# A change to a kernel

A Trainium2 kernel in raw Bass. Each change is traced through the code before it is run; then its result is given, and at the end why.

## The inputs

From the reference program:

~~~python
kernel_name = 'mk_xattn_ffn_d2_seqx_r4_cd0e2e'
~~~

The reference program's inputs, by name, type and shape:

~~~text
x: float32 [16, 256, 256]
itok_S_0_31: int32 [256]
ctx_1024: float32 [16, 256, 256]
mask_1x1xSxS2_fk1: float32 [1, 1, 256, 256]
L0_ffn_w_red: float32 [256, 16]
L0_ffn_wg: float32 [8, 16]
L0_ffn_W1: float32 [8, 256, 512]
L0_ffn_b1: float32 [8, 512]
L0_ffn_W2: float32 [8, 512, 256]
L0_ffn_b2: float32 [8, 256]
L1_xattn_Wq: float32 [256, 256]
L1_xattn_bq: float32 [256]
L1_xattn_Wk: float32 [256, 256]
L1_xattn_bk: float32 [256]
L1_xattn_Wv: float32 [256, 256]
L1_xattn_bv: float32 [256]
L1_xattn_Wo: float32 [256, 256]
L1_xattn_bo: float32 [256]
L1_ffn_gate_w: float32 [1024, 256]
L1_ffn_up_w: float32 [1024, 256]
L1_ffn_down_w: float32 [256, 1024]
L1_ffn_s_in: float32 [1]
L1_ffn_s_in_down: float32 [1]
~~~

## The kernel

This version passes the check below. Parts that the changes do not touch are left out, as marked.

~~~python
from contextlib import ExitStack
import numpy as np
import concourse.bass as bass
from concourse import mybir
ALU = mybir.AluOpType
ACT = mybir.ActivationFunctionType
AX = mybir.AxisListType
F32 = mybir.dt.float32
BF16 = mybir.dt.bfloat16
F16 = mybir.dt.float16
I32 = mybir.dt.int32
I16 = mybir.dt.int16
U32 = mybir.dt.uint32
P = 128
EPS = 1e-5
FAR = 1.0e6
FP4_MAX, FP8_MAX, BLOCK = 6.0, 448.0, 16
FP8_TINY = 2.0 ** -9
FP8_NORM = 2.0 ** -6
FINE = 2.0 ** -14
GRID = 1.5 * 2.0 ** 32
# ... lines 22 to 24 left out
class Steps:
    def __init__(self, eng, sem):
        self.eng, self.sem, self.n, self.i, self.per, self.start = eng, sem, 0, None, 0, 0
    def enter(self, i, per):
        self.i, self.per, self.start = i, per, self.n
    def leave(self, times):
        assert self.n - self.start == self.per, (self.n - self.start, self.per)
        self.n = self.start + self.per * times
        self.i = None
    def put(self, ins):
        ins.then_inc(self.sem, 1)
        self.n += 1
        return self.n
    def need(self, n=None):
        n = self.n if n is None else n
        self.eng.wait_ge(self.sem, n if self.i is None else self.i * self.per + n)
    def link(self, ins):
        self.put(ins)
        self.need()
def two_layers_kernel(nc, x, itok, ctxT, ctxO, mask, w_redT, wgT, W1, b1, W2, b2,
                      WqT, bq, WkT, bk, WvT, bv, bvc, WoT, bo, gate_w, up_w, down_w, s_in, s_in_down, out):
    NT, D = x.shape
    NB, S = ctxT.shape[1], ctxT.shape[3]
    DC = D // P
# ... lines 49 to 62 left out
    C_LG, C_MR, C_ID = D, D + E2, D + E2 + 2
    R2 = NT + P
    NSL = -(-((NT + E2 * (P - 1)) // P) // 8) * 8
# ... lines 66 to 72 stand in the diff
    FF = gate_w.shape[1] * P
    FT = FF // P
    KW = 64
# ... lines 76 to 81 left out
    with es:
        def sb(name, shape, dt=F32, stack=es):
            return stack.enter_context(nc.sbuf_tensor(name, shape, dt))
# ... lines 85 to 88 left out
        bank = [es.enter_context(nc.psum_tensor(f"bank{i}", [P, 512], F32)) for i in range(2)]
# ... lines 90 to 93 left out
        identb = sb("identb", [P, P], BF16)
        ones = sb("ones", [P, P])
        before = sb("before", [P, P])
# ... lines 97 to 205 left out
        ec = ExitStack()
        X2 = sb("X2", [P, NXT, D], F32, ec)
        st2 = sb("st2", [P, NXT, 6], F32, ec)
        mv2 = sb("mv2", [P, NXT, 2], F32, ec)
        sd2 = sb("sd2", [P, NXT], F32, ec)
        rs2 = sb("rs2", [P, NXT], F32, ec)
        nm2 = sb("nm2", [P, NXT], F32, ec)
        gmx = sb("gmx", [P, 12], F32, ec)
        wraw = sb("wraw", [P, 3, FT * D], F32, ec)
        gT = sb("gT", [P, DC, FF], BF16, ec)
# ... lines 216 to 221 stand in the diff
        ctxo = sb("ctxo", [P, D], F32, ec2)
        ctxoT = sb("ctxoT", [P, DC, P], F32, ec2)
        fo = sb("fo", [P, D], F32, ec2)
# ... lines 225 to 228 left out
        V = sb("V", [P, 2, NH * VW], F32, eg)
# ... lines 230 to 240 left out
        nS = [sb(f"nS{h}", [P, NH, KW], F32, en) for h in range(2)]
        nM = [sb(f"nM{h}", [P, NH], F32, en) for h in range(2)]
# ... lines 243 to 245 left out
        ec2.close()
        NQ = 2 * FF
        hh = [sb(f"hh{h}", [P, NQ], F32, ec) for h in range(2)]
# ... lines 249 to 256 stand in the diff
        xqT = sb("xqT", [P, 4, DC, P], BF16, ec)
        hqT = sb("hqT", [P, 2, FT, P], BF16, ec)
        yo = sb("yo", [P, 2, 2, D], F32, ec)
        ec.close()
# ... lines 261 to 263 left out
        NBX, NBH = 4 * D // BLOCK, 2 * NQ // BLOCK
# ... lines 265 to 271 left out
        def top(a):
            return a.bitcast(BF16).rearrange("p (n t) -> p n t", t=2)[:, :, 1]
# ... lines 274 to 302 left out
        n_kc, n_va, n_bo, n_subv = s_cke, s_cve, s_wo, s_sub
        n_S, n_add, n_max, n_sub, n_exp, n_pT, n_pTe, n_pv = [sem(n) for n in ("n_S", "n_add", "n_max", "n_sub", "n_exp", "n_pT", "n_pTe", "n_pv")]
        n_cn, n_cT, n_cTe, n_wo, n_fin = [sem(n) for n in ("n_cn", "n_cT", "n_cTe", "n_wo", "n_fin")]
        s_wl, s_wmx, s_war, s_wq, s_wT, s_wTe = [sem(n) for n in ("s_wl", "s_wmx", "s_war", "s_wq", "s_wT", "s_wTe")]
# ... lines 307 to 309 left out
        s_h, s_gs, s_nm2, s_x4 = sem("s_h"), sem("s_gs"), sem("s_nm2"), sem("s_x4")
# ... lines 311 to 317 left out
        def _(sp):
            def load_expert(e):
                sp.dma_start(W1s[:, bass.ds(e, 1)], W1[:, bass.ds(e, 1)]).then_inc(s_w, 16)
                sp.dma_start(W2s[:, bass.ds(e, 1)], W2[:, bass.ds(e, 1)]).then_inc(s_w, 16)
# ... lines 322 to 332 left out
            sp.dma_start(b1s[:], b1.rearrange("e h -> (e h)").partition_broadcast(P).rearrange("p (e h) -> p e h", e=E2)).then_inc(s_w, 16)
            sp.dma_start(b2s[:], b2.rearrange("e h -> (e h)").partition_broadcast(P).rearrange("p (e h) -> p e h", e=E2)).then_inc(s_w, 16)
# ... lines 335 to 349 left out
            for e in range(0, E2, 2):
                r = sp.value_load(zi[0:1, e:e + 1], min_val=0, max_val=E2 * R2)
                sp.dma_start(rows_d[bass.ds(r, P), :], zeros[:]).then_inc(s_zd, 16)
# ... lines 353 to 357 left out
            def load_group(g, h):
                for u in range(4):
                    r = sp.value_load(b_row[0:1, bass.ds(g * 4 + u, 1)], min_val=0, max_val=E2 * R2)
                    sp.dma_start(row[h][:, u, :], rows_d[bass.ds(r, P), :]).then_inc(s_ld[h], 16)
# ... lines 362 to 375 left out
            sp.dma_start(gmx[:, 6:7], s_in.partition_broadcast(P)).then_inc(s_wl, 16)
            sp.dma_start(gmx[:, 7:8], s_in_down.partition_broadcast(P)).then_inc(s_wl, 16)
            for n, w in enumerate((gate_w, up_w, down_w)):
                sp.dma_start(wraw[:, n, :], w.rearrange("p t d -> p (t d)")).then_inc(s_wl, 16)
# ... lines 380 to 387 left out
        def _(pool):
# ... lines 389 to 421 left out
            def gather(g):
                pool.sem_inc(s_idle, 1)
                for u in range(count1(g)):
                    pool.indirect_dma_start(xg[g % NXG][:, u, :], None, x,
                                            bass.IndirectOffsetOnAxis(ap=idxu[:, 4 * g + u:4 * g + u + 1], axis=0)).then_inc(s_gath[g % NXG], 16)
            def scatter(g):
                pool.wait_ge(s_pos, g + 1)
                pool.sem_inc(s_idle, 1)
# ... lines 430 to 443 left out
            with pool.Fori(0, NG2 // 2) as i:
                for h in range(2):
                    for u in range(4):
                        pool.wait_ge(s_x2, i * 8 + (h * 4 + u + 1))
                        pool.sem_inc(s_idle, 1)
# ... lines 449 to 453 left out
                pool.wait_ge(s_sc2[h], 64 * (NG2 // 2))
            pool.memset(mv2[:], 0.0)
            pool.memset(X2[:, 0:1, :], 0.0)
# ... lines 457 to 462 stand in the diff
                    st.link(pool.memset(nVB[h][0:KW, :, VW - 1], 1.0))
                    st.link(pool.memset(nVB[h][KW:2 * KW, :, 2 * VW - 1], 1.0))
                    pool.sem_inc(s_kbz, 1)
                def context(b):
                    pool.tensor_copy(nCB[:], ctxs[:, bass.ds(b, 2), :, S - KW:S].rearrange("p b c s -> p c b s")).then_inc(n_cb, 1)
                def subtract(b, q):
                    pool.wait_ge(n_max, b * 2 + (q + 1))
                    pool.sem_inc(s_idle, 1)
                    for m in range(POOLED):
                        ins = pool.tensor_scalar(nS[q][:, m, :], nS[q][:, m, :], nM[q][:, m:m + 1], None, ALU.subtract)
                    ins.then_inc(n_sub, 1)
                def batch(b, p=None):
                    subtract(b, 0)
                    if p is not None:
                        pool.wait_ge(n_kv, p)
                        context(b + 3)
                    subtract(b, 1)
                context(0)
# ... lines 481 to 489 stand in the diff
                pool.sem_inc(s_cv, 1)
                with pool.Fori(0, NB) as b:
# ... lines 492 to 499 stand in the diff
            act.wait_ge(s_const, N_CONST)
            act.activation(tscr[:], epsc[:], ACT.Sqrt)
            act.wait_ge(s_pe0, 2)
            act.activation(rnorm[:, 0, :], bank[7][:, 0:E2], ACT.Sqrt).then_inc(s_sq0, 1)
            act.wait_ge(s_gw, 1)
            for c in range(DC):
                ins = act.copy(ctxs[:, 0:NB, c, S:S + E2], gwp[:, c, 0:E2].unsqueeze(1).broadcast_to([P, NB, E2]))
            ins.then_inc(s_gwc, 1)
            for b in range(2):
                act.wait_ge(s_ge1, b + 1)
                act.copy(gexT[:, b, :], bank[4 + b]).then_inc(s_get, 1)
# ... lines 511 to 541 left out
            for e in range(1, E2, 2):
                r = act.value_load(zi[0:1, e:e + 1], min_val=0, max_val=E2 * R2)
                act.dma_start(rows_d[bass.ds(r, P), :], zeros[:]).then_inc(s_zd, 16)
            act.activation(tscr[:], tscr[:], ACT.Gelu)
            def scores_rows(g, h):
                act.wait_ge(s_dl, g + 1)
                act.activation(th[:], dl[:], ACT.Tanh, scale=0.5).then_inc(s_th, 1)
                for p in range(2):
                    act.wait_ge(s_tb, g * 2 + (p + 1))
                    act.copy(xt[h][:, 2 * p:2 * p + 2].rearrange("p u c t -> p (u c t)"), bank[p][:]).then_inc(s_xtb, 1)
            scores_rows(0, 0)
            with act.Fori(0, NG2 // 2) as i:
                for h in range(2):
# ... lines 555 to 558 left out
                    def hidden_out(u):
                        act.wait_ge(s_ht, g * 4 + (u + 1))
                        act.copy(hidT[:, u % 2].rearrange("p c t -> p (c t)"), bank[4 + u % 2][:]).then_inc(s_hte, 1)
# ... lines 562 to 572 left out
            act.wait_ge(s_cst, 1)
            act.activation(sd2[:, 0:5], mv2[:, 0:5, 1], ACT.Sqrt, bias=epsc[:, 0:1]).then_inc(s_csd, 1)
            def other_rows():
# ... lines 576 to 581 stand in the diff
            act.wait_ge(s_flag, 1)
            narrow = act.value_load(flag[0:1, 0:1], min_val=0, max_val=1)
            with act.If(narrow == 1):
                def rows_norm(bt):
                    act.wait_ge(n_ct, bt)
                    for q in range(2):
                        t = bt * 2 + (q + 1)
                        act.activation(xn3[:, q, :], X2[:, bass.ds(t, 1), :].rearrange("p o d -> p (o d)"), ACT.Identity,
                                       bias=nm2[:, bass.ds(t, 1)], scale=rs2[:, bass.ds(t, 1)]).then_inc(n_xn, 1)
                def rows_out(bt):
                    act.wait_ge(n_ct, bt + 1)
                    act.copy(xt3[:].rearrange("p c s -> p (c s)"), bank[6][:]).then_inc(n_xt, 1)
# ... lines 594 to 599 left out
                def values_out(b, q):
                    act.wait_ge(n_cT, b * 2 + (q + 1))
                    act.copy(ctxoT[:].rearrange("p c q -> p (c q)"), bank[0][:, 0:DC * P]).then_inc(n_cTe, 1)
                def exps(b, q):
                    for k in (1, 0):
                        act.wait_ge((n_sub, n_subv)[k], b * 2 + (q + 1))
# ... lines 606 to 608 left out
                def probs_out(b, q):
                    act.wait_ge(n_pT, b * 2 + (q + 1))
                    act.copy(nPT[q][:], turned).then_inc(n_pTe, 1)
# ... lines 612 to 618 left out
                def context_out(b, h, first=False):
                    if not first:
                        act.wait_ge(n_pv, b * 2 - 2)
                    V4 = bank[1][KW * h:KW * h + KW, D:2 * D].rearrange("p (n t w) -> p n t w", t=2, w=HD)
                    for t in range(2):
                        ins = act.copy(nVB[h][KW * t:KW * t + KW, :, VW * t:VW * t + HD], V4[:, :, t, :])
                    ins.then_inc(n_va, 1)
                def batch(b, h, first=False, second=False, p=None, last=False, end=False):
# ... lines 627 to 632 stand in the diff
                            rows_norm(b + 2)
                    if not end:
# ... lines 635 to 644 stand in the diff
                        keys_out(p)
                    if not end:
                        exps(b, 1)
# ... lines 648 to 671 left out
            with act.Else():
                other_rows()
                with act.Fori(0, NB) as b:
                    act.wait_ge(s_ct, b + 1)
                    act.copy(xt3[:].rearrange("p c s -> p (c s)"), bank[0][:]).then_inc(s_cxt, 1)
# ... lines 677 to 680 left out
                    for j in range(2 * NC4):
# ... lines 682 to 684 left out
                        for k in range(2):
                            ins = act.copy(pt[:, 4 * k:4 * k + 4, :].rearrange("p k q -> p (k q)"), bank[5 + k][:])
                        ins.then_inc(s_pTe, 1)
                        if j % NC4 == NC4 - 1:
# ... lines 689 to 694 stand in the diff
            act.activation(tscr[:], tscr[:], ACT.Silu)
            def rows_norm(g):
                for u in range(4):
                    t = g * 4 + (u + 1)
                    ins = act.activation(x4[:, u, :], X2[:, bass.ds(t, 1), :].rearrange("p o d -> p (o d)"), ACT.Identity,
                                         bias=nm2[:, bass.ds(t, 1)], scale=rs2[:, bass.ds(t, 1)])
                ins.then_inc(s_x4, 1)
                act.wait_ge(s_x4, g + 1)
                act.activation(absx, top(x4[:].rearrange("p u d -> p (u d)")), ACT.Abs).then_inc(s_ax, 1)
            def rows_half(g):
                act.wait_ge(s_vx, g + 1)
# ... lines 706 to 717 stand in the diff
            def silu(t, u, first=False):
                for k in range(2):
# ... lines 720 to 722 left out
                    act.activation(sil[:, u % 2, k * 512:(k + 1) * 512], bank[2 + k][:], ACT.Silu,
                                   scale=gmx[:, 8:9]).then_inc(s_sil, 1)
# ... lines 725 to 728 left out
            def hidden_half(g, p):
                act.wait_ge(s_vh, g * 2 + (p + 1))
                act.mul(hf[p][:], top(wraw[:, p, :]), ABOVE).then_inc(s_fh, 1)
            act.wait_ge(s_gs, 1)
# ... lines 733 to 735 left out
            for u in range(4):
                silu(u, u, first=u < 2)
# ... lines 738 to 747 stand in the diff
            def group(i, first=False, last=False):
                t = i * 4 + 4
# ... lines 750 to 780 left out
        def _(pe):
# ... lines 782 to 917 left out
            pe.transpose(bank[6][0:8, 0:P], bound[:], ident[:]).then_inc(s_bndT, 1)
            pe.wait_ge(s_bnd, 2)
# ... lines 920 to 925 stand in the diff
                    if not first:
                        pe.wait_ge(n_qe, bt)
# ... lines 928 to 931 left out
                def keys_values(p, first=False):
                    pe.wait_ge(n_cb, p + 1)
                    if not first:
                        pe.wait_ge(n_va, p * 2)
# ... lines 936 to 965 left out
                def probs_in(b, q, last=False):
                    pe.wait_ge(n_exp, b * 2 + (q + 1))
                    pe.wait_ge(n_add, b * 2 + (q + 1 if last else q + 2))
# ... lines 969 to 973 left out
                def weigh(b, h, q, first=False):
                    pe.wait_ge(n_pTe, b * 2 + (q + 1))
                    if q == 0:
                        pe.wait_ge(n_va, b + 1)
# ... lines 978 to 997 left out
                    ins.then_inc(n_wo, 1)
                def batch(b, h, first=False, p=None, last=False, end=False):
# ... lines 1000 to 1013 stand in the diff
                        project_turn(b - 1, 1)
                    if not last and not end and b is not NB - 2:
# ... lines 1016 to 1023 stand in the diff
                        weigh(b, h, 0, first=first)
                keys_values(0, first=True)
                rows_in(0, first=True)
                queries(0)
                for c in range(DC):
                    ins = pe.matmul(bank[7][:, 0:D], bvcS[:, c:c + 1].broadcast_to([P, P]), WoS[:, c, :], start=c == 0, stop=c == DC - 1)
# ... lines 1030 to 1041 left out
            with pe.Else():
                with pe.Fori(0, NB) as b:
# ... lines 1044 to 1079 left out
                    for j in range(2 * NC4):
# ... lines 1081 to 1099 left out
                        if c == NC4 - 1:
# ... lines 1101 to 1103 left out
                            ins.then_inc(s_cT, 1)
                            pe.wait_ge(s_cTe, b * 2 + (q + 1))
                            for k in range(DC):
# ... lines 1107 to 1124 stand in the diff
                    for c in range(DC):
                        ins = pe.transpose(bank[0][:].bitcast(BF16)[:, (u * DC + c) * P:(u * DC + c + 1) * P],
                                           xq[:, u, c * P:(c + 1) * P], identb[:])
# ... lines 1128 to 1136 left out
            def up(t, u, first=False):
                for k in range(2):
                    if not first:
                        pe.wait_ge(s_h, 2 * t + (k - 1))
                    for c in range(DC):
                        ins = pe.matmul(bank[4 + k][:], xqT[:, u, c, :], uT[:, c, k * 512:(k + 1) * 512],
                                        start=c == 0, stop=c == DC - 1)
                    ins.then_inc(s_um, 1)
            x_in(0)
            pe.wait_ge(s_xqe, 1)
# ... lines 1147 to 1159 stand in the diff
                    ins = pe.transpose(bank[(6, 0, 6, 6)[u]][:].bitcast(BF16)[:, c * P:(c + 1) * P],
                                       hq[u // 2][:, ((u % 2) * FT + c) * P:((u % 2) * FT + c + 1) * P], identb[:])
                ins.then_inc(s_hT, 1)
# ... lines 1163 to 1199 left out
        def _(v):
            st = Steps(v, s_v)
            tt, ts, red = v.tensor_tensor, v.tensor_scalar, v.tensor_reduce
            def bc(ap, n):
                return ap.unsqueeze(2).broadcast_to([ap.shape[0], ap.shape[1], n])
# ... lines 1205 to 1213 left out
            tt(ohs[:], bm(iota_c[:, 0:E1], 2), bc(itf[:], E1), ALU.is_equal).then_inc(s_dv0, 1)
# ... lines 1215 to 1218 left out
            ts(wredT_s[:], wredT_s[:], wmean[:, 1:2], None, ALU.subtract).then_inc(s_cen, 1)
# ... lines 1220 to 1273 left out
            def stats1(g):
# ... lines 1275 to 1278 left out
                v.sem_inc(s_idle, 1)
# ... lines 1280 to 1292 left out
            def row_stats(g):
# ... lines 1294 to 1298 left out
                v.sem_inc(s_idle, 1)
# ... lines 1300 to 1305 left out
            def choice(g):
# ... lines 1307 to 1310 left out
                v.sem_inc(s_idle, 1)
# ... lines 1312 to 1314 left out
                v.sem_inc(s_idle, 1)
# ... lines 1316 to 1320 left out
                tt(ohb[:, 0:m], oh[:, 0:m], bc(valid[:, 4 * g:4 * g + m], E2), ALU.mult).then_inc(s_oh, 1)
# ... lines 1322 to 1382 left out
            def next_rows(g, h, idx):
# ... lines 1384 to 1386 left out
                tt(dl[:], R[:, :, C_LG:C_LG + E2], bc(lmx[:], E2), ALU.subtract).then_inc(s_dl, 1)
                for u in range(4):
                    ts(xn0[:, u, :], R[:, u, 0:D], R[:, u, C_MR:C_MR + 1], R[:, u, C_MR + 1:C_MR + 2],
                       ALU.subtract, ALU.mult).then_inc(s_xb, 1)
            def next_scores(g, h):
# ... lines 1392 to 1402 left out
                v.sem_inc(s_idle, 1)
# ... lines 1404 to 1440 left out
            red(bound[:, 2:3], boundc[:], AX.X, ALU.max).then_inc(s_bnd, 1)
            v.drain().then_inc(s_bdone, 1)
            v.wait_ge(s_bndT, 1)
            red(boundm[:], bank[6][0:8, 0:P], AX.X, ALU.max).then_inc(s_bnd, 1)
# ... lines 1445 to 1457 left out
            def all_rows(done):
                v.sem_inc(s_idle, 1)
                for t in range(1, NTILE + 1):
                    ins = v.bn_aggr(mv2[:, t, :], st2[:, t, :])
                ins.then_inc(done, 1)
            v.wait_ge(s_bdone, 3)
            v.wait_ge(s_kbz, 1)
            def some_stats(k, steps):
                v.wait_ge(s_cx[k], 16)
                v.sem_inc(s_idle, 1)
# ... lines 1468 to 1470 left out
                v.sem_inc(s_idle, 1)
# ... lines 1472 to 1474 left out
            def inverse_rows(part, steps):
                v.wait_ge(s_csd, part + 1)
                r = (slice(0, 5), slice(5, NXT))[part]
                steps.link(v.reciprocal(rs2[:, r], sd2[:, r]))
                v.scalar_tensor_tensor(nm2[:, r], mv2[:, r, 0], -1.0, rs2[:, r], ALU.mult, ALU.mult).then_inc(s_nm2, 1)
            some_stats(0, st)
            def normed(out_, t):
                src = X2[:, bass.ds(t + 1, 1), :].rearrange("p o d -> p (o d)")
                if len(out_.shape) == 3:
                    src = src.rearrange("p (b k) -> p b k", k=BLOCK)
# ... lines 1485 to 1495 stand in the diff
                def keys_in(p, b, h):
                    v.wait_ge(n_kc, p + 1)
                    tt(nKB[h][:].rearrange("p c (t s) -> p c t s", t=2), nK[:, :, h, :].unsqueeze(2).broadcast_to([P, DC, 2, KW]),
                       own2[:].unsqueeze(1).unsqueeze(3).broadcast_to([P, DC, 2, KW]), ALU.mult).then_inc(n_kb, 1)
                def masked(b, q):
# ... lines 1501 to 1512 stand in the diff
                    stn.link(v.reciprocal(rsum[:], O3[:, :, HD]))
                    tt(nC[q][:].rearrange("p (h w) -> p h w", w=HD), O3[:, :, 0:HD], bc(rsum[:], HD),
                       ALU.mult).then_inc(n_cn, 1)
                def add_rows(b, q):
                    v.wait_ge(n_wo, b * 2 + (q + 1))
                    stn.link(tt(fo[:], bank[0][:, D:2 * D], boS[:], ALU.add))
                    xr = X2[:, bass.ds(b * 2 + (q + 1), 1), :].rearrange("p o d -> p (o d)")
                    tt(xr, fo[:], xr, ALU.add).then_inc(n_fin, 1)
                def new_stats(b, q):
                    v.wait_ge(n_fin, b * 2 + (q + 2))
                    return v.bn_stats(st2[:, bass.ds(b * 2 + (q + 1), 1), :].rearrange("p o w -> p (o w)"),
                                      X2[:, bass.ds(b * 2 + (q + 1), 1), :].rearrange("p o d -> p (o d)"))
# ... lines 1525 to 1531 left out
                masked(0, 0)
                shift(0, 0)
                for k in range(3, 6):
                    some_stats(k, stn)
                keys_in(0, 1, 1)
                masked(0, 1)
                shift(0, 1)
# ... lines 1539 to 1570 stand in the diff
                    divide(b, q)
                    add_rows(b, q)
                    ins = new_stats(b, q)
                stn.link(ins)
                all_rows(s_dst)
            with v.Else():
                stg = Steps(v, s_vg)
# ... lines 1578 to 1581 left out
                with v.Fori(0, NB) as b:
# ... lines 1583 to 1585 left out
                    for n in range(DC):
                        v.wait_ge(s_ck, b * DC + (n + 1))
                        v.scalar_tensor_tensor(KB[:, n, :].rearrange("p (h s) -> p h s", h=HG), bm(bank[1 + n][:, 0:S], HG),
                                               bkS[:, n:n + 1], bc(ownh[:], S), ALU.add, ALU.mult).then_inc(s_cke, 1)
# ... lines 1590 to 1593 left out
                    for j in range(2 * NC4):
# ... lines 1595 to 1604 left out
                        tt(sm[:, j % 2], sm[:, j % 2], bc(nm[:, j % 2, :], S), ALU.subtract).then_inc(s_sub, 1)
                        if c == NC4 - 1:
                            v.wait_ge(s_pv, b * 8 + (j + 1))
                            O3 = bank[7][:, 0:NH * VW].rearrange("p (h w) -> p h w", w=VW)
                            stg.link(v.reciprocal(rsum[:], O3[:, :, HD]))
                            tt(ctxo[:].rearrange("p (h w) -> p h w", w=HD), O3[:, :, 0:HD], bc(rsum[:], HD), ALU.mult).then_inc(s_cn, 1)
                            v.wait_ge(s_wo, b * 2 + (q + 1))
                            stg.link(tt(fo[:], bank[1][:, 0:D], boS[:], ALU.add))
# ... lines 1613 to 1619 stand in the diff
                stg.link(ins)
                all_rows(s_dst)
            v.drain().then_inc(s_cdone, 1)
            v.wait_ge(s_cdone, 4)
            v.wait_ge(s_dsd, 1)
# ... lines 1625 to 1700 stand in the diff
                n = BLOCK // 2
                a = a.rearrange("p (t k b) -> p t k b", t=t, k=BLOCK)
# ... lines 1703 to 1731 left out
            def hidden_scaled(p):
                tt(blocks(wraw[:, p, :], 2), blocks(hh[p][:], 2), each_block(inv4[:, pair_c[p]], 2), ALU.mult).then_inc(s_vh, 1)
# ... lines 1734 to 1743 left out
            def hidden_quantised(p):
                tt(blocks(hq[p][:], 2), blocks(hf[p][:], 2), each_block(scb[:, pair_c[p]], 2), ALU.mult).then_inc(s_hq, 1)
            def product(t, u):
                for k in range(2):
                    v.wait_ge(s_sil, 2 * t + (k + 1))
                    v.wait_ge(s_um, 2 * t + (k + 1))
                    o = (u % 2) * FF + k * 512
                    v.scalar_tensor_tensor(hh[u // 2][:, o:o + 512], bank[4 + k][:], gmx[:, 11:12],
                                           sil[:, u % 2, k * 512:(k + 1) * 512], ALU.mult, ALU.mult).then_inc(s_h, 1)
            def results(g, ks=(0, 1)):
                for k in ks:
                    v.wait_ge(s_dn, g * 4 + (2 * k + 2))
                    v.wait_ge(s_out[k], g * 16 + 16)
                    v.scalar_tensor_tensor(yo[:, k], bank[(1, 7)[k]][:].rearrange("p (t d) -> p t d", t=2), gmx[:, 10:11],
                                           X2[:, bass.ds(g * 4 + (2 * k + 1), 2), :], ALU.mult, ALU.add).then_inc(s_y, 2)
            def group(g, later):
# ... lines 1760 to 1780 left out
                product(t + 2, 2)
                hidden_quantised(1)
                product(t + 3, 3)
                if later:
                    results(g - 1, (1,))
            rows_sizes(0)
# ... lines 1787 to 1796 stand in the diff
                group(i + 1, True)
                st.leave(NTILE // 4 - 2)
# ... lines 1799 to 1810 left out
def kernel(x, itok_S_0_31, ctx_1024, mask_1x1xSxS2_fk1, L0_ffn_w_red, L0_ffn_wg, L0_ffn_W1, L0_ffn_b1, L0_ffn_W2,
# ... lines 1812 to 1817 left out
    B, S, D = x.shape
    NH, HD = 16, D // 16
    FF = L1_ffn_gate_w.shape[0]
# ... lines 1821 to 1829 left out
    def part(a, axis):
# ... lines 1831 to 1865 left out
    args = [nc.dram_tensor(f"in_{k}", a.shape, mybir.dt.from_np(a.dtype), kind="ExternalInput").ap()
            for k, a in arrays.items()]
    args.append(nc.dram_tensor("out", (B * S, D), F32, kind="ExternalOutput").ap())
# ... lines 1869 to 1873 left out
~~~

## The check

Each version is built for the chip and then run in the instruction-level simulator with its race detector on. The run must end, and the outputs must be finite and agree with the reference within bounds. A version can fail by a data race, a semaphore race, a deadlock, NaN or inf, wrong values, a read of memory that it has not written, or a refusal by the build. The simulator fills memory that was never written with NaN and refuses most reads of bytes that still belong to an earlier tile.

## Change 1, to the kernel above

~~~diff
--- before.py
+++ after.py
@@ -66,7 +66,8 @@
     NG2 = NSL // 4
     NSX = NSL + 8
     NH = 16
-    POOLED = 9
+    POOLED = 7
+    SLOTS = 8
     HD = D // NH
     VW = HD + 1
     NC4 = NH // 4
@@ -216,6 +217,13 @@
         uT = sb("uT", [P, DC, FF], BF16, ec)
         dT = sb("dT", [P, FT, D], BF16, ec)
         ec2 = ExitStack()
+        NWB = 3 * FT * D // BLOCK
+        wq = sb("wq", [P, 3 * FT * D], BF16, ec2)
+        wblk = sb("wblk", [P, 6, NWB], F32, ec2)
+        wblkb = sb("wblkb", [P, NWB], BF16, ec2)
+        wt = sb("wt", [P, 3 * FT * D // SLOTS], F32, ec2)
+        wb1 = sb("wb1", [P, 3 * FT * D // SLOTS], F16, ec2)
+        wb2 = sb("wb2", [P, 3 * FT * D // SLOTS], F16, ec2)
         xn3 = sb("xn3", [P, 2, D], F32, ec2)
         xt3 = sb("xt3", [P, DC, S], F32, ec2)
         rsum = sb("rsum", [P, NH], F32, ec2)
@@ -249,8 +257,6 @@
         qb1 = sb("qb1", [P, NQ], F16, ec)
         qb2 = sb("qb2", [P, NQ], F16, ec)
         hq = [sb(f"hq{h}", [P, NQ], BF16, ec) for h in range(2)]
-        blk = sb("blk", [P, 6, 3 * NQ // BLOCK], F32, ec)
-        blkb = sb("blkb", [P, 3 * NQ // BLOCK], BF16, ec)
         sil = sb("sil", [P, 2, FF], F32, ec)
         x4 = sb("x4", [P, 4, D], F32, ec)
         xq = sb("xq", [P, 4, D], BF16, ec)
@@ -457,6 +463,9 @@
             pool.memset(X2[:, NTILE + 1:NXT, :], 0.0).then_inc(s_kbz, 1)
             pool.wait_ge(s_flag, 1)
             narrow = pool.value_load(flag[0:1, 0:1], min_val=0, max_val=1)
+            def weight_maxima():
+                pool.wait_ge(s_wmx, 1)
+                pool.partition_all_reduce(gmx[:, 3:6], gmx[:, 0:3], P, bass.bass_isa.ReduceOp.max).then_inc(s_war, 1)
             with pool.If(narrow == 1):
                 for h in range(2):
                     st.link(pool.memset(nVB[h][:], 0.0))
@@ -481,9 +490,13 @@
                 pool.wait_ge(n_kv, 1)
                 context(2)
                 batch(0)
-                with pool.Fori(0, NB // 2 - 2) as i:
-                    batch(i * 2 + 1, p=i + 2)
-                    batch(i * 2 + 2)
+                batch(1, p=2)
+                pool.sem_inc(n_sub, 1)
+                pool.sem_inc(n_sub, 1)
+                weight_maxima()
+                with pool.Fori(0, NB // 2 - 3) as i:
+                    batch(i * 2 + 3, p=i + 3)
+                    batch(i * 2 + 4)
                 for b in range(NB - 3, NB):
                     batch(b)
             with pool.Else():
@@ -492,8 +505,7 @@
                     pool.wait_ge(s_cv, b + 1)
                     pool.tensor_copy(cb[:], ctxs[:, bass.ds(b, 1), :, 0:S].rearrange("p o c s -> p (o c) s")).then_inc(s_cb, 1)
                 pool.wait_ge(s_cv, NB + 1)
-            pool.wait_ge(s_wmx, 1)
-            pool.partition_all_reduce(gmx[:, 3:6], gmx[:, 0:3], P, bass.bass_isa.ReduceOp.max).then_inc(s_war, 1)
+                weight_maxima()
             pool.drain().then_inc(s_cdone, 1)
         @block.scalar
         def _(act):
@@ -576,6 +588,10 @@
                 act.wait_ge(s_cst, NTILE // 4)
                 act.activation(sd2[:, 5:NXT], mv2[:, 5:NXT, 1], ACT.Sqrt, bias=epsc[:, 0:1]).then_inc(s_csd, 1)
                 act.activation(tscr[:], tscr[:], ACT.Exp)
+            def weights_out(t):
+                act.wait_ge(s_wT, t + 1)
+                to = (gT[:, :, 0:512], gT[:, :, 512:1024], uT[:, :, 0:512], uT[:, :, 512:1024], dT[:, :, 0:P], dT[:, :, P:2 * P])[t]
+                act.copy(to, bank[(1, 6)[t % 2]][:].bitcast(BF16).rearrange("p (c o) -> p c o", c=DC if t < 4 else FT)).then_inc(s_wTe, 1)
             act.wait_ge(s_cw, 16 * 10)
             act.mul(bq4[:], bqS[:], 0.25).then_inc(s_add, 1)
             act.wait_ge(s_add, 1)
@@ -627,6 +643,10 @@
                     if not first:
                         probs_out(b - 1, 1)
                         values_out(b - 1, 0)
+                    if last:
+                        weights_out(0)
+                    if end:
+                        weights_out(3)
                     if not last and not end:
                         queries_out(b + 1, 1 - h)
                         if b is not NB - 2:
@@ -635,10 +655,17 @@
                         exps(b, 0)
                     if not last and not end:
                         context_out(b + 1, 1 - h, first=first)
+                    if last:
+                        weights_out(1)
                     if not first:
                         values_out(b - 1, 1)
                     if not end:
                         probs_out(b, 0)
+                    if last:
+                        weights_out(2)
+                    if end:
+                        weights_out(4)
+                        weights_out(5)
                     if not last and not end and b is not NB - 2:
                         rows_out(b + 2)
                     if p is not None:
@@ -689,6 +716,8 @@
                             act.wait_ge(s_cT, b * 2 + (j // NC4 + 1))
                             act.copy(ctxoT[:].rearrange("p c q -> p (c q)"), bank[0][:, 0:DC * P]).then_inc(s_cTe, 1)
                 act.wait_ge(s_fin, 2 * NB)
+                for t in range(6):
+                    weights_out(t)
             act.drain().then_inc(s_cdone, 1)
             act.wait_ge(s_dst, 1)
             act.activation(sd2[:], mv2[:, :, 1], ACT.Sqrt, bias=epsc[:, 0:1]).then_inc(s_dsd, 1)
@@ -706,12 +735,6 @@
                 act.mul(xf, top(x4[:].rearrange("p u d -> p (u d)")), ABOVE).then_inc(s_fx, 1)
             act.wait_ge(s_nm2, 3)
             rows_norm(0)
-            for n in range(2):
-                for k in range(2):
-                    act.wait_ge(s_wT, 2 * n + k + 1)
-                    ins = act.copy((gT, uT)[n][:, :, k * 512:(k + 1) * 512],
-                                   bank[k][:].bitcast(BF16).rearrange("p (c o) -> p c o", c=DC))
-                    ins.then_inc(s_wTe, 1)
             def x_out(g):
                 act.wait_ge(s_xqT, g + 1)
                 act.copy(xqT[:].rearrange("p u c t -> p (u c t)"), bank[0][:].bitcast(BF16)).then_inc(s_xqe, 1)
@@ -738,10 +761,6 @@
                 if u:
                     hidden_size(u - 1, u - 1)
             hidden_size(3, 3)
-            for t in range(DC):
-                act.wait_ge(s_wT, 4 + t + 1)
-                act.copy(dT[:, :, t * P:(t + 1) * P], bank[t][:].bitcast(BF16)
-                         .rearrange("p (c o) -> p c o", c=FT)).then_inc(s_wTe, 1)
             def hidden_out(g, u):
                 act.wait_ge(s_hT, g * 4 + (u + 1))
                 act.copy(hqT[:, u % 2].rearrange("p c t -> p (c t)"), bank[(6, 0, 6, 6)[u]][:].bitcast(BF16)).then_inc(s_hTe, 1)
@@ -920,6 +939,18 @@
             pe.transpose(bank[6][0:1, P:P + 8], boundm[:], ident[0:8, 0:8]).then_inc(s_bndT, 1)
             pe.wait_ge(s_flag, 1)
             narrow = pe.value_load(flag[0:1, 0:1], min_val=0, max_val=1)
+            def weights_in(r):
+                if r == 0:
+                    pe.wait_ge(s_wq, SLOTS)
+                if r >= 2:
+                    pe.wait_ge(s_wTe, r - 1)
+                for m in range(8):
+                    if r < 4:
+                        o, d = (m % DC * 4 + m // DC) * P, r * 8 * P + m * P
+                    else:
+                        o, d = m * P, r * 8 * P + m * P
+                    ins = pe.transpose(bank[(1, 6)[r % 2]][:].bitcast(BF16)[:, o:o + P], wq[:, d:d + P], identb[:])
+                ins.then_inc(s_wT, 1)
             with pe.If(narrow == 1):
                 def rows_in(bt, first=False):
                     pe.wait_ge(n_xn, bt * 2 + 2)
@@ -1000,14 +1031,23 @@
                     if not first:
                         probs_in(b - 1, 1, last=end)
                         project_turn(b - 1, 0)
+                    if end:
+                        weights_in(3)
                     if not last and not end:
                         queries(b + 1)
                     if not first:
                         project(b - 1, 0)
+                    if last:
+                        pe.wait_ge(n_va, NB)
+                        weights_in(0)
                     if not end:
                         score(b, h, 1, first=first)
                     if not first:
                         weigh(b - 1, 1 - h, 1)
+                    if last:
+                        weights_in(1)
+                    if end:
+                        weights_in(4)
                     if not end:
                         probs_in(b, 0)
                     if not first:
@@ -1016,8 +1056,12 @@
                         rows_in(b + 2)
                     if p is not None:
                         keys_values(p)
+                    if end:
+                        weights_in(5)
                     if not first:
                         project(b - 1, 1)
+                    if last:
+                        weights_in(2)
                     if not last and not end:
                         score(b + 1, 1 - h, 0)
                     if not end:
@@ -1107,18 +1151,10 @@
                                 ins = pe.matmul(bank[1][:, 0:D], ctxoT[:, k, :], WoS[:, k, :], start=k == 0, stop=k == DC - 1)
                             ins.then_inc(s_wo, 1)
                 pe.wait_ge(s_fin, 2 * NB)
+                for t in range(6):
+                    weights_in(t)
             pe.drain().then_inc(s_cdone, 1)
-            for n in range(2):
-                pe.wait_ge(s_wq, n + 1)
-                for k in range(2):
-                    if n:
-                        pe.wait_ge(s_wTe, k + 1)
-                    for c in range(DC):
-                        for t in range(4):
-                            o, d = (c * 4 + t) * P, ((4 * k + t) * DC + c) * P
-                            ins = pe.transpose(bank[k][:].bitcast(BF16)[:, o:o + P], hq[n % 2][:, d:d + P], identb[:])
-                    ins.then_inc(s_wT, 1)
-            pe.wait_ge(s_wTe, 4)
+            pe.wait_ge(s_wTe, 6)
             def x_in(g):
                 pe.wait_ge(s_xq, g + 1)
                 for u in range(4):
@@ -1147,13 +1183,6 @@
             for u in range(4):
                 gate(u, u, first=u == 0)
                 up(u, u, first=u == 0)
-            pe.wait_ge(s_wq, 3)
-            for t in range(DC):
-                for c in range(FT):
-                    ins = pe.transpose(bank[t][:].bitcast(BF16)[:, c * P:(c + 1) * P],
-                                       hq[0][:, (t * FT + c) * P:(t * FT + c + 1) * P], identb[:])
-                ins.then_inc(s_wT, 1)
-            pe.wait_ge(s_wTe, 6)
             def hidden_in(i, u):
                 pe.wait_ge(s_hq, i * 2 + (u // 2 + 1))
                 for c in range(FT):
@@ -1485,11 +1514,67 @@
                 return ts(out_, src,
                           mv2[:, bass.ds(t + 1, 1), 0:1].rearrange("p o d -> p (o d)"), rs2[:, bass.ds(t + 1, 1)],
                           ALU.subtract, ALU.mult)
-            def weight_sizes():
-                v.wait_ge(s_wl, 16 * 5)
+            spans = [slice(n * NWB // 3, (n + 1) * NWB // 3) for n in range(3)]
+            tiles = (4 * FT, 4 * FT, DC)
+            amax, e8, m8_, sc8, inv8, tmp = (wblk[:, k] for k in range(6))
+            def weight_sizes(steps, ns):
+                for n in ns:
+                    ins = red(amax[:, spans[n]].rearrange("p (t b) -> p t b", t=tiles[n]),
+                              wraw[:, n, :].rearrange("p (t k b) -> p t b k", t=tiles[n], k=BLOCK), AX.X, ALU.max,
+                              apply_absolute_value=True)
+                steps.link(ins)
+            def weight_maxima():
                 for n in range(3):
-                    ins = red(gmx[:, n:n + 1], wraw[:, n, :], AX.X, ALU.max, apply_absolute_value=True)
+                    ins = red(gmx[:, n:n + 1], amax[:, spans[n]], AX.X, ALU.max)
                 ins.then_inc(s_wmx, 1)
+            def weight_scales(steps):
+                v.wait_ge(s_war, 1)
+                steps.link(v.reciprocal(gmx[:, 3:6], gmx[:, 3:6]))
+                steps.link(ts(gmx[:, 3:6], gmx[:, 3:6], FP8_MAX * FP4_MAX, None, ALU.mult))
+                for n in range(3):
+                    ins = ts(tmp[:, spans[n]], amax[:, spans[n]], 1.0 / FP4_MAX, gmx[:, 3 + n:4 + n], ALU.mult, ALU.mult)
+                steps.link(ins)
+                steps.link(ts(amax, tmp, FP8_MAX, None, ALU.min))
+                steps.link(ts(e8.bitcast(I32), amax.bitcast(I32), 0x7F800000, None, ALU.bitwise_and))
+                steps.link(ts(m8_, e8, FP8_NORM, 1.5 * 2.0 ** 20, ALU.max, ALU.mult))
+            def weight_inverses(steps):
+                steps.link(tt(tmp, amax, m8_, ALU.add))
+                steps.link(tt(sc8, tmp, m8_, ALU.subtract))
+                steps.link(ts(tmp, sc8, FP8_TINY, None, ALU.max))
+                steps.link(v.reciprocal(inv8, tmp))
+                ts(wblkb[:], sc8, 1.0 / FINE, None, ALU.mult)
+                for n in range(3):
+                    ins = ts(inv8[:, spans[n]], inv8[:, spans[n]], gmx[:, 3 + n:4 + n], FINE, ALU.mult, ALU.mult)
+                steps.link(ins)
+            def activation_scales(steps):
+                steps.link(ts(gmx[:, 8:10], gmx[:, 3:5], gmx[:, 6:7], None, ALU.mult))
+                steps.link(ts(gmx[:, 10:11], gmx[:, 5:6], gmx[:, 7:8], None, ALU.mult))
+                steps.link(v.reciprocal(gmx[:, 8:11], gmx[:, 8:11]))
+                steps.link(ts(gmx[:, 11:12], gmx[:, 9:10], gmx[:, 7:8], 1.0 / FP4_MAX, ALU.mult, ALU.mult))
+                v.sem_inc(s_gs, 1)
+            NGU, NDN = 2 * FT * D // SLOTS, FT * D // SLOTS
+            TGU, BDN = 8 * FT // SLOTS, D * FT // DC // BLOCK // SLOTS
+            def weight_part(buf):
+                return (buf[:, 0:NGU].rearrange("p (t k b) -> p t k b", t=TGU, k=BLOCK),
+                        buf[:, NGU:NGU + NDN].rearrange("p (t k b) -> p t k b", t=DC, k=BLOCK))
+            def weight_slot(k, a):
+                return (a[:, 0:2 * FT * D][:, bass.ds(k * NGU, NGU)].rearrange("p (t k b) -> p t k b", t=TGU, k=BLOCK),
+                        a[:, 2 * FT * D:3 * FT * D].rearrange("p (t k b) -> p t k b", t=DC, k=BLOCK)[:, :, :, bass.ds(k * BDN, BDN)])
+            def weight_blocks(k, a):
+                gu = a[:, 0:2 * NWB // 3][:, bass.ds(k * (NGU // BLOCK), NGU // BLOCK)].rearrange("p (t b) -> p t b", t=TGU)
+                dn = a[:, spans[2]].rearrange("p (t b) -> p t b", t=DC)[:, :, bass.ds(k * BDN, BDN)]
+                return [x.unsqueeze(2).broadcast_to([P, x.shape[1], BLOCK, x.shape[2]]) for x in (gu, dn)]
+            def weight_scaled(k, steps):
+                for to, src, m in zip(weight_part(wt), weight_slot(k, wraw[:].rearrange("p n d -> p (n d)")), weight_blocks(k, inv8)):
+                    ins = tt(to, src, m, ALU.mult)
+                steps.link(ins)
+                steps.link(ts(wb1[:], top(wt[:]), FP4_MAX * FINE, -FP4_MAX * FINE, ALU.min, ALU.max))
+            def weight_rounded(k, steps):
+                steps.link(ts(wb1[:].bitcast(I16), wb1[:].bitcast(I16), 1, None, ALU.bitwise_or))
+                steps.link(ts(wb2[:].bitcast(I16), wb1[:].bitcast(I16), GRID, GRID, ALU.add, ALU.subtract))
+                for to, src, m in zip(weight_slot(k, wq), weight_part(wb2), weight_blocks(k, wblkb)):
+                    ins = tt(to, src, m, ALU.mult)
+                ins.then_inc(s_wq, 1)
             with v.If(narrow == 1):
                 stn = Steps(v, s_vn)
                 v.wait_ge(s_kbz, 3)
@@ -1501,12 +1586,16 @@
                     v.wait_ge(n_S, b * 2 + (q + 1))
                     tt(nS[q][:].rearrange("p (k m) s -> p k m s", k=4), scored.rearrange("p k (m s) -> p k m s", m=4),
                        maskS[:, q, S - KW:S].unsqueeze(1).unsqueeze(1).broadcast_to([P, 4, 4, KW]), ALU.add).then_inc(n_add, 1)
-                def shift(b, q):
+                def shift(b, q, full=False):
                     v.wait_ge(n_add, b * 2 + (q + 1))
-                    red(nM[q][:], nS[q][:], AX.X, ALU.max).then_inc(n_max, 1)
-                    v.wait_ge(n_max, b * 2 + (q + 1))
-                    rest = nS[q][:, POOLED:NH, :]
-                    tt(rest, rest, bc(nM[q][:, POOLED:NH], KW), ALU.subtract).then_inc(n_subv, 1)
+                    if full:
+                        stn.link(red(nM[q][:], nS[q][:], AX.X, ALU.max))
+                        v.sem_inc(n_max, 1)
+                    else:
+                        red(nM[q][:], nS[q][:], AX.X, ALU.max).then_inc(n_max, 1)
+                        v.wait_ge(n_max, b * 2 + (q + 1))
+                    own = slice(0 if full else POOLED, NH)
+                    tt(nS[q][:, own, :], nS[q][:, own, :], bc(nM[q][:, own], KW), ALU.subtract).then_inc(n_subv, 1)
                 def divide(b, q):
                     v.wait_ge(n_pv, b * 2 + (q + 1))
                     O3 = bank[7][:, 0:NH * VW].rearrange("p (h w) -> p h w", w=VW)
@@ -1539,32 +1628,46 @@
                 for k in range(6, NTILE // 4):
                     some_stats(k, stn)
                 inverse_rows(1, stn)
+                v.wait_ge(s_wl, 16 * 5)
+                weight_sizes(stn, (0, 1))
                 masked(1, 0)
                 v.wait_ge(n_fin, 1)
-                with v.Fori(0, NB // 2 - 1) as i:
-                    stn.enter(i, 8)
-                    for b, h, p in ((i * 2 + 1, 1, i + 1), (i * 2 + 2, 0, i + 1)):
-                        divide(b - 1, 0)
-                        shift(b, 0)
-                        keys_in(p, b + 1, 1 - h)
-                        add_rows(b - 1, 0)
-                        new_stats(b - 1, 0)
-                        masked(b, 1)
-                        divide(b - 1, 1)
-                        shift(b, 1)
-                        add_rows(b - 1, 1)
-                        new_stats(b - 1, 1)
-                        masked(b + 1, 0)
-                    stn.leave(NB // 2 - 1)
+                def batch(b, h, p, full=False, between=None, behind=None):
+                    divide(b - 1, 0)
+                    shift(b, 0, full)
+                    keys_in(p, b + 1, 1 - h)
+                    if between:
+                        between()
+                    add_rows(b - 1, 0)
+                    masked(b, 1)
+                    new_stats(b - 1, 0)
+                    divide(b - 1, 1)
+                    shift(b, 1, full)
+                    if behind:
+                        behind()
+                    add_rows(b - 1, 1)
+                    masked(b + 1, 0)
+                    new_stats(b - 1, 1)
+                batch(1, 1, 1, between=lambda: weight_sizes(stn, (2,)), behind=weight_maxima)
+                batch(2, 0, 1, full=True)
+                batch(3, 1, 2, behind=lambda: weight_scales(stn))
+                batch(4, 0, 2, between=lambda: weight_inverses(stn), behind=lambda: activation_scales(stn))
+                with v.Fori(0, SLOTS // 2) as i:
+                    stn.enter(i, 8 + 2 * 4)
+                    batch(i * 2 + 5, 1, i + 3, between=lambda: weight_scaled(i * 2, stn), behind=lambda: weight_rounded(i * 2, stn))
+                    batch(i * 2 + 6, 0, i + 3, between=lambda: weight_scaled(i * 2 + 1, stn),
+                          behind=lambda: weight_rounded(i * 2 + 1, stn))
+                    stn.leave(SLOTS // 2)
+                batch(NB - 3, 1, NB // 2 - 1)
+                batch(NB - 2, 0, NB // 2 - 1)
                 b = NB - 1
                 divide(b - 1, 0)
                 shift(b, 0)
                 add_rows(b - 1, 0)
+                masked(b, 1)
                 new_stats(b - 1, 0)
-                masked(b, 1)
                 divide(b - 1, 1)
                 shift(b, 1)
-                weight_sizes()
                 add_rows(b - 1, 1)
                 new_stats(b - 1, 1)
                 for q in range(2):
@@ -1613,7 +1716,15 @@
                             xr = X2[:, bass.ds(b * 2 + (q + 1), 1), :].rearrange("p o d -> p (o d)")
                             tt(xr, fo[:], xr, ALU.add).then_inc(s_fin, 1)
                     stg.leave(NB)
-                weight_sizes()
+                v.wait_ge(s_wl, 16 * 5)
+                weight_sizes(stg, range(3))
+                weight_maxima()
+                weight_scales(stg)
+                weight_inverses(stg)
+                activation_scales(stg)
+                for k in range(SLOTS):
+                    weight_scaled(k, stg)
+                    weight_rounded(k, stg)
                 v.wait_ge(s_fin, 2 * NB)
                 for t in range(1, NTILE + 1):
                     ins = v.bn_stats(st2[:, t, :], X2[:, t, :])
@@ -1625,76 +1736,6 @@
             st.link(v.reciprocal(rs2[:], sd2[:]))
             st.link(ts(rs2[:], rs2[:], gmx[:, 6:7], 1.0 / FP4_MAX, ALU.mult, ALU.mult))
             v.scalar_tensor_tensor(nm2[:], mv2[:, :, 0], -1.0, rs2[:], ALU.mult, ALU.mult).then_inc(s_nm2, 1)
-            def scales(parts):
-                n, spans = 0, []
-                for src, nt, nb, gs in parts:
-                    spans.append(slice(n, n + nt * nb))
-                    n += nt * nb
-                amax, e8, m8_, sc8, inv8, tmp = (blk[:, r, 0:n] for r in range(6))
-                for (src, nt, nb, gs), o in zip(parts, spans):
-                    ins = red(amax[:, o].rearrange("p (t b) -> p t b", t=nt), src.rearrange("p t k b -> p t b k"),
-                              AX.X, ALU.max, apply_absolute_value=True)
-                st.link(ins)
-                for (src, nt, nb, gs), o in zip(parts, spans):
-                    ins = ts(tmp[:, o], amax[:, o], 1.0 / FP4_MAX, gs, ALU.mult, ALU.mult)
-                st.link(ins)
-                st.link(ts(amax, tmp, FP8_MAX, None, ALU.min))
-                st.link(ts(e8.bitcast(I32), amax.bitcast(I32), 0x7F800000, None, ALU.bitwise_and))
-                st.link(ts(m8_, e8, FP8_NORM, 1.5 * 2.0 ** 20, ALU.max, ALU.mult))
-                st.link(tt(tmp, amax, m8_, ALU.add))
-                st.link(tt(sc8, tmp, m8_, ALU.subtract))
-                st.link(ts(tmp, sc8, FP8_TINY, None, ALU.max))
-                st.link(v.reciprocal(inv8, tmp))
-                ts(blkb[:, 0:n], sc8, 1.0 / FINE, None, ALU.mult)
-                for (src, nt, nb, gs), o in zip(parts, spans):
-                    ins = ts(inv8[:, o], inv8[:, o], gs, FINE, ALU.mult, ALU.mult)
-                st.link(ins)
-            def values(*parts, fill=None):
-                room = ((qb1[:], qb2[:]), (wraw[:, 2, 0:NQ // 2].bitcast(F16), wraw[:, 2, NQ // 2:NQ].bitcast(F16)))
-                last = [None, None]
-                def each(op):
-                    for k, (dst, src, a, nt, nb, o, read, done) in enumerate(parts):
-                        if last[k]:
-                            st.need(last[k])
-                        n = nt * nb * BLOCK
-                        last[k] = st.put(op(parts[k], room[k][0][:, 0:n], room[k][1][:, 0:n]))
-                def v4(ap, part):
-                    return ap.rearrange("p (t k b) -> p t k b", t=part[3], k=BLOCK)
-                def spread(ap, part):
-                    nt, nb, o = part[3:6]
-                    return (ap[:, o:o + nt * nb].rearrange("p (t b) -> p t b", t=nt).unsqueeze(2)
-                            .broadcast_to([P, nt, BLOCK, nb]))
-                each(lambda q, b1, b2: tt(v4(q[2], q), q[1], spread(blk[:, 4], q), ALU.mult))
-                each(lambda q, b1, b2: ts(b1, top(q[2]), FP4_MAX * FINE, -FP4_MAX * FINE, ALU.min, ALU.max))
-                if fill:
-                    fill(0)
-                each(lambda q, b1, b2: ts(b1.bitcast(I16), b1.bitcast(I16), 1, None, ALU.bitwise_or))
-                for q in parts:
-                    if q[6]:
-                        v.sem_inc(q[6], 1)
-                if fill:
-                    fill(1)
-                each(lambda q, b1, b2: ts(b2.bitcast(I16), b1.bitcast(I16), GRID, GRID, ALU.add, ALU.subtract))
-                if fill:
-                    fill(2)
-                for k, q in enumerate(parts):
-                    st.need(last[k])
-                    tt(v4(q[0], q), v4(room[k][1][:, 0:q[3] * q[4] * BLOCK], q), spread(blkb[:], q), ALU.mult).then_inc(q[7], 1)
-                    if fill and k == 0:
-                        fill(3)
-            v.wait_ge(s_war, 1)
-            st.link(v.reciprocal(gmx[:, 3:6], gmx[:, 3:6]))
-            st.link(ts(gmx[:, 3:6], gmx[:, 3:6], FP8_MAX * FP4_MAX, None, ALU.mult))
-            weights = [(wraw[:, n, :].rearrange("p (t k b) -> p t k b", t=nt, k=BLOCK), nt, FT * D // nt // BLOCK,
-                        gmx[:, 3 + n:4 + n]) for n, nt in enumerate((4 * FT, 4 * FT, DC))]
-            scales(weights)
-            for n in range(2):
-                values((hq[n][:], weights[n][0], hh[0][:], *weights[n][1:3], NQ // BLOCK * n, None, s_wq))
-            st.link(ts(gmx[:, 8:10], gmx[:, 3:5], gmx[:, 6:7], None, ALU.mult))
-            st.link(ts(gmx[:, 10:11], gmx[:, 5:6], gmx[:, 7:8], None, ALU.mult))
-            st.link(v.reciprocal(gmx[:, 8:11], gmx[:, 8:11]))
-            st.link(ts(gmx[:, 11:12], gmx[:, 9:10], gmx[:, 7:8], 1.0 / FP4_MAX, ALU.mult, ALU.mult))
-            v.sem_inc(s_gs, 1)
             for k in range(2):
                 v.sem_inc(s_out[k], 16)
             def halves(a, temps, t, nb, out_):
@@ -1787,10 +1828,8 @@
             block_scales(rows_c)
             rows_scaled()
             rows_quantised(0)
-            v.wait_ge(s_wT, 2)
-            values((hq[0][:], weights[2][0], wraw[:, 0, :], *weights[2][1:3], 2 * NQ // BLOCK, None, s_wq),
-                   fill=lambda u: product(u, u))
-            v.wait_ge(s_wT, 6)
+            for u in range(4):
+                product(u, u)
             group(0, False)
             with v.Fori(0, NTILE // 4 - 2) as i:
                 st.enter(i, 19)
~~~

### Trace

1. The hunks, in order.
- POOLED goes from 9 to 7, and SLOTS = 8 is new.
- ec2 gains wq, wblk, wblkb, wt, wb1 and wb2. blk and blkb leave ec.
- Pool: `weight_maxima` moves into both branches. In the narrow branch, batch 2 is replaced by two `pool.sem_inc(n_sub, 1)`, and the Fori starts at batch 3.
- Act: `weights_out(t)` reads banks 1 and 6, and its calls sit in the last and end batches and in Else. The old copies go.
- PE: `weights_in(r)` writes banks 1 and 6 from wq. The old transposes go.
- Vector: the weight quantiser is cut into 8 slots (s_wq, s_wmx, s_war, s_gs). `shift` gains `full`. The batches are peeled and masked/new_stats are swapped. `scales` and `values` go.

2. Batch counts. Vector runs batches 1 to 4, then Fori(0, 4) for 5 to 12, then NB-3, NB-2 and NB-1. This fits only NB = 16. Pool runs 0, 1, then Fori(0, 16//2-3 = 5) for 3 to 12, then 13, 14, 15. Pool skips exactly batch 2, which is vector's `full=True` batch. Context: `batch(3, p=3)` copies context(6), and the last trip, i = 4, is b = 11, p = 7, context(14). keys_in pairs are p = 1,1,2,2,3,3,...,7,7. All agree.

3. Step count in the vector loop: `stn.enter(i, 8 + 2 * 4)`. Each batch has two divide links and two add_rows links, so 8 for two batches. Each slot has 2 links in weight_scaled and 2 in weight_rounded, so 8 for two slots. The total of 16 meets the assertion in `leave`.

4. Shapes, taking D = 256 and FF = 1024 (the halves 0:512 and 512:1024 of gT and P:2P of dT fit this). FT = 8, wraw is [P,3,2048], and NWB = 384. NGU = 512 = 8·16·4. NDN = 256 = 2·16·8, with BDN = 8. wt holds 768 = 512 + 256. The gate/up block slice is 32 = 8·4 at k·32, and the last k = 7 ends at 256. Down blocks end at 64 per tile. wq is covered completely by k = 0..7, and s_wq ends at 8, matching `pe.wait_ge(s_wq, SLOTS)`.

5. Transposes. The old code had d = ((4k+t)·DC+c)·P and o = (c·4+t)·P. The new m = t·DC + c gives o = (m%2·4+m//2)·P and d = r·1024 + m·P. For r = 1, m = 3: c = 1, t = 1, o = 5P, d = 11P; the old form gives (5·2+1)P = 11P. Rounds 4 and 5 start at 4096 and 5120, the two down tiles. Eight bf16 blocks fill one 2 KiB bank.

6. Do scratch buffers race between slots? wt is read by the clamp, which is linked. wb1 is linked twice. wb2 and wblkb are read by the final unlinked tt; the next write of wb2 comes after many later linked instructions of the same FIFO engine. The gmx chain is linked, `v.wait_ge(s_wl, 16 * 5)` covers columns 6 and 7 and wraw, and `v.wait_ge(s_war, 1)` covers 3:6. s_gs is raised after a link. No hazard here.

7. Can the tail deadlock? In the last batch PE does weights_in(0), score, weigh, weights_in(1), probs_in(b,0), project_turn(b-1,1), project, weights_in(2), which waits s_wTe ≥ 1. Act does values_out(b-1,0), weights_out(0), exps(b,0), weights_out(1), values_out(b-1,1), probs_out, weights_out(2). Act's weights_out(0) needs n_va = NB, which context_out gave a batch earlier. In the end batch, weights_in(3), (4), (5) need s_wTe 2, 3, 4. Act supplies 3 before the end batch and 4 from weights_out(3), before it waits on project_turn(b-1,1). Both orders advance. Bank 1's values are guarded by `pe.wait_ge(n_va, NB)`; the last reader of bank 6 and the query banks are in left-out lines.

8. Pool reduce: weight_maxima on Pool waits s_wmx, raised in vector batch 1 after shift(1,1). Vector waits s_war only after shift(3,1), which needs no Pool batch 3. Progress holds unless Act needs Pool in between; Pool has already given batch 1, and batch 2 needs none.

9. Batch 2 on Act: is the whole of nS subtracted before the exps? `for k in (1, 0)` waits n_subv ≥ 5 first, and the full subtraction raises n_subv. The n_sub wait for batch 2 may then be met early without harm. On vector, the full form does `stn.link(red(...))` before `v.sem_inc(n_max, 1)`, so that increment follows completion.

10. What precedes the Pool increments? Batch 1 ends with subtract(1, 1): seven tensor_scalar on nS[1], the last with `ins.then_inc(n_sub, 1)`, meant to bring n_sub from 3 to 4. The next two instructions are `pool.sem_inc(n_sub, 1)`, with no wait, link or drain between. The Trainium skill's PSUM page puts sem ops among sequencer-only instructions, which wait only for earlier ones to be dispatched, not completed. So a sem_inc can fire while the seven subtractions still run.

11. Numbers for that. Before: n_sub = 3 once subtract(1,0) is complete. sem_inc gives 4 and the second gives 5, both possibly before the tensor_scalar's own increment, which then gives 6. Act's exps(1, 1) waits `n_sub >= 1*2 + 2 = 4`. It is thus met by either the subtraction or the bare increment. Does n_subv close it? That covers rows 7 to 15 only; rows 0 to 6 belong to Pool. n_max ≥ 4 gates the start of the subtraction, not its end. The same applies to exps(1, 0), waiting for 3, if subtract(1,0) is still in flight, though less readily.

12. Does any other line order it? Act's wait is on n_sub alone for those rows. Elsewhere the code puts a link in front of sem_inc when the increment announces engine work (`st.link(pool.memset(...))` before `pool.sem_inc(s_kbz, 1)`). The s_idle increments are never waited on in printed lines. Nothing closes this one. The consequence would be Exp reading nS[1] rows 0 to 6 during Pool's write, but the semaphore fault comes before that data race.

13. Else branch: Act and PE wait s_fin = 2·NB before banks 1 and 6 are used, vector fills all 8 slots before its own s_fin wait, and Pool's weight_maxima follows its loop. The old s_wT waits 2 and 6 on vector guarded hq[0] and hh reuse; now wq is read before the s_cdone barrier of 4, so hh laid over ec2 is safe.

14. Weighing. Layouts, counts and the tail order hold. The standing fault is the pair of unguarded `pool.sem_inc(n_sub, 1)`, which lets two different increments meet Act's wait for 4. The forecast is a semaphore race. The residual doubt is whether the checker treats Pool's sem_inc as ordered behind the preceding engine instruction.

Verdict before the run: it fails with a semaphore race (chance of passing: 36 in 100).

### Result

The version failed with a semaphore race.

~~~text
SemaphoreRace: Pool (I-999) increments semaphore 215:n_sub from 4 to 5 and is not ordered after Activation (I-1600)'s wait for it >= 3, which can be met by Pool (I-987) (incremented it to 3) and also by this update: on hardware the wait may pass after either.
~~~

## Trying a fix

Steps 10 and 11 found it. Pool I-999 is the first bare `pool.sem_inc(n_sub, 1)`, 4 to 5; Activation I-1600 is `exps(1, 0)` waiting for 3; I-987 is `subtract(1, 0)`. Pool must see 4, both batch 1 subtractions complete, before announcing batch 2.

~~~diff
--- before.py
+++ after.py
@@ -492,4 +492,5 @@
                 batch(0)
                 batch(1, p=2)
+                pool.wait_ge(n_sub, 4)
                 pool.sem_inc(n_sub, 1)
                 pool.sem_inc(n_sub, 1)
~~~

Batches 0 and 1 raise `n_sub` to exactly 4 through their subtractions, so the wait can end without the bare increments. Those then follow every increment counted by the waits for 3 and 4, and the two follow each other in program order. No cycle arises, since Pool waits only for its own finished work. The tail's use of banks 1 and 6 rests partly on left-out lines, and a second fault there may have been hidden. Chance of passing: 77 in 100.

The patched version passed the check.

The pass confirms that the wait for 4 closes the reported race and that no second fault shows in the simulator, the tail on banks 1 and 6 included; it was not run on a chip. The patch cures the fault. It adds one wait: Pool's sequencer stops until `subtract(1, 1)` has completed before it goes on to the bare increments and `weight_maxima()`.

## Why change 1 failed

The rule is that, for a wait for at least a count, an increment that the wait did not count is safe when it is ordered after the increments that the wait counts, or after the wait itself; it races when it is ordered after neither and can meet the wait in place of an increment that the wait counts. The message reports such an increment and the wait that it can meet; the Trainium skill's PSUM page gives the mechanism at work on Pool's sequencer.

Before the change, every printed n_sub increment rode on an engine instruction. By the skill page a chip would be exposed too: Exp could read rows 0 to 6 of nS before or during their subtraction (not run).

The trace in hindsight. Steps 10 and 11 decided it, and they hold. Step 11 led with the wait for 4 and gave the wait for 3 second, "though less readily"; the message names the one for 3, and both have the same repair. Step 13 is wrong in one clause: the old s_wT waits on Vector count transposes that read hq, so they guarded hq[0] and not hh; this has no bearing on the fault. The doubt left in step 14, whether the checker orders a Pool sem_inc behind the preceding engine instruction, is settled: it does not. The patched version supports the closures of steps 7 and 8 on deadlock and of steps 4 and 5 on layout, in the simulator. Step 7 left the last reader of bank 6 and the query banks to left-out lines. The trace named no second fault, and the run showed none.

To carry over. When an engine's work for one loop trip is replaced by bare sem_inc instructions on the same semaphore, check that they are ordered after the preceding engine-attached increments, for example by a wait for that count, or after the waits that count those increments. Otherwise they can meet waits meant for that earlier work.
